# A change to a kernel

A Trainium2 kernel in Tile for eight cores. Each change is traced through the code before it is run; then its result is given, and at the end why.

## The inputs

From the reference program:

~~~python
kernel_name = 'mk_conv_seq_d1_conv_nchw512_3166ad'
_drawn_inputs = setup_float32
def setup_float32(seed: int = 0):
    np.random.seed(seed)
    _w = jnp.asarray
    def _rec_inputs():
        import jax
        import jax.numpy as jnp
        _gk = jax.random.key(0)
        x = 7.22e-05 + 1 * jax.random.normal(jax.random.fold_in(_gk, 1), (16, 512, 32, 32), jnp.float32)
        return x
    x = _rec_inputs()
    def _L0_conv_setup():
        import jax, jax.numpy as jnp
        import numpy as np
        import math
        C = 512
        G = 32
        EPS = 1e-05
        def _group_norm(x, gamma, beta):
            b, c, h, w = x.shape
            xg = x.reshape(b, G, c // G * h * w)
            mu = jnp.mean(xg, axis=-1, keepdims=True)
            var = jnp.var(xg, axis=-1, keepdims=True)
            xn = ((xg - mu) / jnp.sqrt(var + EPS)).reshape(b, c, h, w)
            return xn * gamma[None, :, None, None] + beta[None, :, None, None]
        key = jax.random.key(0)
        ks = jax.random.split(key, 7)
        B, H, W = (16, 32, 32)
        x = jax.random.normal(ks[0], (B, C, H, W), dtype=jnp.float32)
        gamma = jnp.ones((C,), dtype=jnp.float32)
        beta = jnp.zeros((C,), dtype=jnp.float32)
        fan = 1.0 / math.sqrt(C)
        qkv_w = jax.random.uniform(ks[1], (3 * C, C), minval=-fan, maxval=fan, dtype=jnp.float32)
        qkv_b = jax.random.uniform(ks[2], (3 * C,), minval=-fan, maxval=fan, dtype=jnp.float32)
        proj_w = jax.random.uniform(ks[3], (C, C), minval=-fan, maxval=fan, dtype=jnp.float32)
        proj_b = jax.random.uniform(ks[4], (C,), minval=-fan, maxval=fan, dtype=jnp.float32)
        return {'x': x, 'gamma': gamma, 'beta': beta, 'qkv_w': qkv_w, 'qkv_b': qkv_b, 'proj_w': proj_w, 'proj_b': proj_b}
    _L0_conv_all = _L0_conv_setup()
    _L0_conv_in = {k: v for k, v in _L0_conv_all.items() if k in ('gamma', 'beta', 'qkv_w', 'qkv_b', 'proj_w', 'proj_b', )}
    del _L0_conv_all
    return {
        "x": x,
        "L0_conv_gamma": _L0_conv_in["gamma"],
        "L0_conv_beta": _L0_conv_in["beta"],
        "L0_conv_qkv_w": _L0_conv_in["qkv_w"],
        "L0_conv_qkv_b": _L0_conv_in["qkv_b"],
        "L0_conv_proj_w": _L0_conv_in["proj_w"],
        "L0_conv_proj_b": _L0_conv_in["proj_b"],
    }
def setup_float32(seed=0):
    import zlib
    import numpy as np
    out = dict(_drawn_inputs(seed))
    spreads = {'L0_conv_gamma': (1.0, 0.6), 'L0_conv_beta': (0.0, 0.1)}
    factors = {'L0_conv_qkv_b': 3.791}
    for name, (base, spread) in spreads.items():
        noise = np.random.default_rng([zlib.crc32(name.encode()), seed]).standard_normal(out[name].shape)
        drawn = base * np.exp(spread * noise) if base else spread * noise
        out[name] = jnp.asarray(drawn.astype(out[name].dtype))
    for name, factor in factors.items():
        out[name] = (out[name] * factor).astype(out[name].dtype)
    return out
def setup_inputs():
    return {k: jnp.asarray(v).astype(jnp.bfloat16) for k, v in setup_float32(0).items()}
~~~

## The kernel

This version passes the check below.

~~~python
import math
from concourse import mybir, bass
from concourse.libnrt import PhysicalAddress, logical_to_physical_core_id, get_dma_mask_from_physical
ET = mybir.EngineType
AF = mybir.ActivationFunctionType
ALU = mybir.AluOpType
AX = mybir.AxisListType
BF = mybir.dt.bfloat16
F32 = mybir.dt.float32
I32 = mybir.dt.int32
SCALE = 1.0 / math.sqrt(512.0)
EPS = 1e-5
LOG_SUM_MAX = 30.0
def input_shard_spec():
    core = ("core_a", "core_b", "hbm")
    return {
        "x": (core, None, None, None),
        "L0_conv_proj_w": (core, None),
        "L0_conv_proj_b": (core,),
    }
def kernel(tc, ins, outs):
    nc = tc.nc
    out = outs[0]
    x = ins["x"]
    qkv_w, qkv_b = ins["L0_conv_qkv_w"], ins["L0_conv_qkv_b"]
    proj_w, proj_b = ins["L0_conv_proj_w"], ins["L0_conv_proj_b"]
    gamma, beta = ins["L0_conv_gamma"], ins["L0_conv_beta"]
    xr = x[:, :, :, :].rearrange("b (k p) h w -> b p k (h w)", p=128)
    own = out[:, :, :, :].rearrange("(r b) (k p) h w -> b k p r (h w)", p=128, b=2)
    wr = qkv_w[:, :].rearrange("(t k p) c -> t p k c", p=128, t=3)
    br = qkv_b[:].rearrange("(t k p) -> t p k", p=128, t=3)
    from contextlib import ExitStack
    with ExitStack() as es:
        sb = lambda name, bufs: es.enter_context(tc.sbuf_pool(name=name, bufs=bufs))
        const, wp, act2, act1, pp, pq, work, st = (
            sb("const", 1), sb("wp", 1), sb("act2", 2), sb("act1", 1), sb("pp", 2), sb("pq", 2),
            sb("work", 2), sb("st", 8))
        ps_s = es.enter_context(tc.psum_pool(name="ps_s", bufs=2))
        ps_m = es.enter_context(tc.psum_pool(name="ps_m", bufs=3))
        ps_t = es.enter_context(tc.psum_pool(name="ps_t", bufs=1))
        lands = [[const.tile([128, 7, 512], BF, name=f"land{h}{j}") for j in range(4)] for h in range(2)]
        land_aps = [l[:] for hl in lands for l in hl]
        every = const.tile([128, 8, 320], BF, name="every")
        group = [list(range(8))]
        xs = [const.tile([128, 4, 1024], BF, name=f"x{b}") for b in range(2)]
        wqk = wp.tile([128, 4, 2, 512], BF, name="wqk")
        wv = wp.tile([128, 4, 512], BF, name="wv")
        pw = wp.tile([64, 512], BF, name="pw")
        cols = const.tile([128, 4, 4], BF, name="cols")
        wqkr = qkv_w[:, :].rearrange("(t k p) c -> k p t c", p=128, t=3)
        for k in range(2):
            nc.sync.dma_start(out=xs[0][:, k], in_=xr[0][:, k])
        nc.sync.dma_start(out=cols[:, 0], in_=gamma[:].rearrange("(k p) -> p k", p=128))
        nc.sync.dma_start(out=wqk[:, 0], in_=wqkr[0][:, 0:2])
        nc.sync.dma_start(out=cols[:, 1], in_=beta[:].rearrange("(k p) -> p k", p=128))
        for k in range(1, 4):
            nc.sync.dma_start(out=wqk[:, k], in_=wqkr[k][:, 0:2])
        for k in range(2, 4):
            nc.sync.dma_start(out=xs[0][:, k], in_=xr[0][:, k])
        nc.sync.dma_start(out=wv[:], in_=wr[2])
        for k in range(0, 4, 2):
            nc.sync.dma_start(out=xs[1][:, k:k + 2], in_=xr[1][:, k:k + 2])
        for i in range(2):
            nc.gpsimd.dma_start(out=cols[:, 2 + i], in_=br[2 * i])
        nc.gpsimd.dma_start(out=pw[:], in_=proj_w[:, :])
        bprow = const.tile([1, 64], BF, name="bprow")
        nc.gpsimd.dma_start(out=bprow[:], in_=proj_b[:].rearrange("(o f) -> o f", o=1))
        ones = const.tile([128, 128], BF, name="ones")
        ident = const.tile([128, 128], BF, name="ident")
        grp = const.tile([128, 8, 16], F32, name="grp")
        mine = const.tile([128, 320], BF, name="mine")
        gmat = const.tile([128, 4, 512], BF, name="gmat")
        kq = const.tile([128, 4], F32, name="kq")
        mt = const.tile([128, 4, 512], BF, name="mt")
        crow = const.tile([128, 512], BF, name="crow")
        cvec = const.tile([128, 4], F32, name="cvec")
        warm = const.tile([128, 512], BF, name="warm")
        nc.vector.memset(warm[:], 0.0)
        nc.vector.memset(ones[:], 1.0)
        nc.vector.memset(grp[:], 1.0 / 16)
        nc.vector.memset(mine[:, 256:320], 0.0)
        nc.gpsimd.affine_select(out=grp[:], in_=grp[:], compare_op=ALU.is_ge, fill=0.0, base=0,
                                pattern=[[-16, 8], [0, 16]], channel_multiplier=1)
        nc.gpsimd.affine_select(out=grp[:], in_=grp[:], compare_op=ALU.is_ge, fill=0.0, base=15,
                                pattern=[[16, 8], [0, 16]], channel_multiplier=-1)
        nc.gpsimd.affine_select(out=ident[:], in_=ones[:], compare_op=ALU.is_equal, fill=0.0, base=0,
                                pattern=[[-1, 128]], channel_multiplier=1)
        def stats_chunk(b, k, bn, mv, halves=2):
            for j in range(halves):
                nc.vector.bn_stats(out=bn[:, k, j], in_=xs[b][:, k, j * 512:(j + 1) * 512])
            nc.vector.bn_aggr(out=mv[:, k], in_=bn[:, k, 0:halves])
        def stats_sums(b, k, lo, acc):
            junk = work.tile([128, 1024], BF, name="junk")[:, lo:1024]
            src = xs[b][:, k, lo:1024]
            nc.scalar.activation(out=junk, in_=src, func=AF.Copy, scale=1.0 / 1024, accum_out=acc[:, 0:1])
            yield
            nc.scalar.activation(out=junk, in_=src, func=AF.Square, scale=1.0 / 32, accum_out=acc[:, 1:2])
        def moments(mv, ex, ks):
            nc.vector.tensor_tensor(out=ex[:, ks, 1], in0=mv[:, ks, 0], in1=mv[:, ks, 0], op=ALU.mult)
            nc.vector.tensor_copy(ex[:, ks, 0], mv[:, ks, 0])
            nc.vector.tensor_tensor(out=ex[:, ks, 1], in0=ex[:, ks, 1], in1=mv[:, ks, 1], op=ALU.add)
        groups = grp[:].rearrange("p a b -> p (a b)")
        def group_means(ex, ks):
            w = ks.stop - ks.start
            pg = ps_t.tile([128, 4, 2], F32, name="small")[:, 0:w]
            nc.tensor.matmul(pg, lhsT=groups, rhs=ex[:, ks], start=True, stop=True)
            var = work.tile([128, 4], F32, name="var")[:, 0:w]
            nc.scalar.activation(out=var, in_=pg[:, :, 0], func=AF.Square)
            return pg, var
        def affine_begin(gs, var):
            nc.vector.tensor_tensor(out=var, in0=gs[:, :, 1], in1=var, op=ALU.subtract)
            nc.vector.tensor_scalar(out=var, in0=var, scalar1=0.0, scalar2=EPS, op0=ALU.max, op1=ALU.add)
            nc.scalar.activation(out=var, in_=var, func=AF.Ln)
            nc.scalar.activation(out=var, in_=var, func=AF.Exp, scale=-0.5)
        def affine(ex, d, bv, ks):
            means = group_means(ex, ks)
            affine_begin(*means)
            affine_end(*means, d, bv, ks)
        def affine_end(gs, var, d, bv, ks):
            nc.vector.tensor_tensor(out=d[:, ks], in0=cols[:, 0, ks], in1=var, op=ALU.mult)
            nc.vector.tensor_tensor(out=bv[:, ks], in0=gs[:, :, 0], in1=d[:, ks], op=ALU.mult)
            nc.vector.tensor_tensor(out=bv[:, ks], in0=cols[:, 1, ks], in1=bv[:, ks], op=ALU.subtract)
        def normalize(b, ht, k, d, bv, eng=None):
            (eng or nc.vector).tensor_scalar(out=ht[:, k], in0=xs[b][:, k], scalar1=d[:, k:k + 1], scalar2=bv[:, k:k + 1],
                                    op0=ALU.mult, op1=ALU.add)
        def evac(i, dst, src):
            if i % 2:
                nc.vector.tensor_copy(dst, src)
            else:
                nc.scalar.copy(out=dst, in_=src)
        def u_step(ht, pu, n, c2, c1):
            nc.tensor.matmul(pu, lhsT=gmat[:, c1, c2 * 128:(c2 + 1) * 128], rhs=ht[:, c1, n * 512:(n + 1) * 512],
                             start=(c1 == 0), stop=(c1 == 3))
        def u_out(u, pu, n, c2):
            dst = u[:, c2, n * 512:(n + 1) * 512]
            if c2 % 2:
                nc.vector.tensor_scalar(out=dst, in0=pu, scalar1=kq[:, c2:c2 + 1], scalar2=None, op0=ALU.add)
            else:
                nc.scalar.activation(out=dst, in_=pu, func=AF.Identity, bias=kq[:, c2:c2 + 1], scale=1.0)
        def project_u(ht, u, n, c2):
            pu = ps_m.tile([128, 512], F32, name="mm")[:]
            for c1 in range(4):
                u_step(ht, pu, n, c2, c1)
            u_out(u, pu, n, c2)
        def v_mm(ht, m):
            pv = ps_m.tile([128, 512], F32, name="mm")
            for c in range(4):
                nc.tensor.matmul(pv[:], lhsT=ht[:, c, m * 128:(m + 1) * 128], rhs=mt[:, c], start=(c == 0), stop=(c == 3))
            return pv
        def project_v(ht, v, m):
            pv = v_mm(ht, m)
            evac(m, v[:, m], pv[:])
        class Span:
            def __init__(self, ht, u, n0, w):
                self.ht, self.u, self.n0, self.w = ht, u, n0, w
                self.p = (pp if w == 512 else pq).tile([128, 8, w], BF, name=f"p{w}")
                self.q = work.tile([128, 2, w], BF, name=f"q{w}")
            def pair(self, j, between=None, add=True):
                n0, w = self.n0, self.w
                s = ps_s.tile([128, 2, 512], F32, name="s")
                for i in range(2):
                    m = 2 * j + i
                    for c in range(4):
                        if between and (i, c) == (1, 2):
                            between()
                        nc.tensor.matmul(s[:, i, 0:w], lhsT=self.ht[:, c, m * 128:(m + 1) * 128],
                                         rhs=self.u[:, c, n0:n0 + w], start=(c == 0), stop=(c == 3))
                nc.scalar.activation(out=self.p[:, 2 * j:2 * j + 2], in_=s[:, :, 0:w], func=AF.Exp, scale=SCALE)
                if add:
                    self.add(j)
            def add(self, j):
                q, p = self.q, self.p
                if j == 3 and self.w < 512:
                    return
                nc.vector.tensor_tensor(out=q[:, 1 if j else 0], in0=p[:, 2 * j], in1=p[:, 2 * j + 1], op=ALU.add)
                if j:
                    nc.vector.tensor_tensor(out=q[:, 0], in0=q[:, 0], in1=q[:, 1], op=ALU.add)
            def sums(self):
                lp = ps_t.tile([128, 512], F32, name="small")[:, 0:self.w]
                parts = [self.q[:, 0]] + ([self.p[:, 6], self.p[:, 7]] if self.w < 512 else [])
                for i, part in enumerate(parts):
                    nc.tensor.matmul(lp, lhsT=ones[:], rhs=part, start=(i == 0), stop=(i == len(parts) - 1))
                nc.scalar.activation(out=self.ln, in_=lp, func=AF.Ln)
                nc.scalar.activation(out=self.linv, in_=self.ln, func=AF.Exp, scale=-1.0)
            def total(self):
                self.ln = work.tile([128, 512], F32, name="ln")[:, 0:self.w]
                self.linv = work.tile([128, 512], F32, name="linv")[:, 0:self.w]
                self.sums()
            def largest(self, ext):
                nc.vector.tensor_reduce(out=ext, in_=self.ln[0:1], axis=AX.X, op=ALU.max, apply_absolute_value=True)
            def check(self, ext):
                self.total()
                self.largest(ext)
            def redo(self):
                ht, u, p = self.ht, self.u, self.p
                for t in range(self.w // 128):
                    n0 = self.n0 + t * 128
                    def scores(i):
                        s = ps_t.tile([128, 512], F32, name="small")
                        for c in range(4):
                            nc.tensor.matmul(s[:], lhsT=u[:, c, n0:n0 + 128], rhs=ht[:, c, i * 512:(i + 1) * 512],
                                             start=(c == 0), stop=(c == 3))
                        return s
                    mx = work.tile([128, 2], F32, name="mx")
                    for i in range(2):
                        nc.vector.tensor_reduce(out=mx[:, i:i + 1], in_=scores(i)[:], axis=AX.X, op=ALU.max)
                    nc.vector.tensor_tensor(out=mx[:, 0:1], in0=mx[:, 0:1], in1=mx[:, 1:2], op=ALU.max)
                    nc.vector.tensor_scalar(out=mx[:, 0:1], in0=mx[:, 0:1], scalar1=-SCALE, scalar2=None, op0=ALU.mult)
                    pn = work.tile([128, 1024], BF, name="junk")
                    for i in range(2):
                        nc.scalar.activation(out=pn[:, i * 512:(i + 1) * 512], in_=scores(i)[:], func=AF.Exp, scale=SCALE,
                                             bias=mx[:, 0:1])
                    for m in range(8):
                        tp = ps_t.tile([128, 128], BF, name="small")
                        nc.tensor.transpose(tp[:], pn[:, m * 128:(m + 1) * 128], ident[:])
                        nc.vector.tensor_copy(p[:, m, t * 128:(t + 1) * 128], tp[:])
                for j in range(4):
                    self.add(j)
                self.sums()
        def raise_flag(ext):
            flag = work.tile([1, 1], I32, name="flag")
            nc.vector.tensor_scalar(out=flag[:], in0=ext, scalar1=LOG_SUM_MAX, scalar2=None, op0=ALU.is_gt)
            return flag
        def guard(flag, span, again=()):
            rv = nc.values_load(flag[0:1, 0:1], engines=(ET.PE, ET.Activation, ET.DVE), min_val=0, max_val=1)
            with tc.If(rv > 0):
                span.redo()
                for v, ob, po in again:
                    av_mm(span, v, ob, po)
        def open_collective(n):
            return tc.collective(replica_groups=group, shared_outs=land_aps, sems=n, alternate_barrier_sems=True)
        def send(cc, sem, land, first, b, span, ob, o):
            dst = own[b, ob][:, :, span.n0:span.n0 + span.w]
            for arm in tc.SwitchCoreId([ET.Pool, ET.SP], n=256):
                base = arm.logical - arm.logical % 8
                rank = arm.logical % 8
                phys = lambda r: logical_to_physical_core_id(base + r, arm.node_id_4)
                t = PhysicalAddress.from_phys(phys(0), node_id=arm.node_id_4)
                if rank:
                    cc.remote_dma(land[:, rank - 1], o, remote_sem=sem, pid=t.pnc, routing_id=t.rid,
                                  dma_engine_mask=get_dma_mask_from_physical(arm.pa.phys, t.phys))
                else:
                    if first:
                        cc.wait_entry_barrier(synchronizes=land_aps)
                    tot = sum(get_dma_mask_from_physical(phys(r), t.phys).bit_count() for r in range(1, 8))
                    cc.wait_inc(sem, tot, acquire=[land])
                    nc.sync.dma_start(out=dst[:, 0], in_=o)
                    nc.sync.dma_start(out=dst[:, 1:8], in_=land)
        def av_mm(span, v, ob, po, ms=range(8)):
            for m in ms:
                nc.tensor.matmul(po, lhsT=v[:, m, ob * 128:(ob + 1) * 128], rhs=span.p[:, m],
                                 start=(m == 0), stop=(m == 7))
        def av_out(cc, b, span, ob, po):
            n0, w = span.n0, span.w
            t = work.tile([128, 512], F32, name="t")[:, 0:w]
            nc.vector.tensor_tensor(out=t, in0=po, in1=span.linv, op=ALU.mult)
            o = st.tile([128, 512], BF, name="o")[:, 0:w]
            nc.vector.scalar_tensor_tensor(out=o, in0=t, scalar=cvec[:, ob:ob + 1], in1=xs[b][:, ob, n0:n0 + w],
                                           op0=ALU.add, op1=ALU.add)
            if w == 512:
                k, land = n0 // 512 * 4 + ob, lands[n0 // 512][ob][:]
            else:
                k = n0 // 256 * 4 - 4 + ob
                land = lands[1][k // 2 - 2][:].rearrange("p r (a f) -> p a r f", a=2)[:, k % 2]
            send(cc, cc.sems[k], land, k == 0, b, span, ob, o)
        def attend(cc, b, span, v, ob):
            po = ps_m.tile([128, 512], F32, name="mm")[:, 0:span.w]
            av_mm(span, v, ob, po)
            av_out(cc, b, span, ob, po)
        with tc.manual_schedule(engines={ET.PE, ET.Activation, ET.DVE}):
            nc.scalar.preload_act_table_set("natural_log_exp_and_others")
            wps = ps_m.tile([128, 512], F32, name="mm")
            for _ in range(9):
                nc.tensor.matmul(wps[:], lhsT=warm[:, 0:128], rhs=warm[:], start=True, stop=True)
            mv = work.tile([128, 4, 2], F32, name="mv")
            bn = work.tile([128, 4, 2, 6], F32, name="bn")
            acc = work.tile([128, 2, 2], F32, name="acc")
            ex = work.tile([128, 4, 2], F32, name="ex")
            d = work.tile([128, 4], F32, name="d")
            bv = work.tile([128, 4], F32, name="bv")
            gps = [ps_s.tile([128, 2, 512], F32, name="s") for _ in range(2)]
            h0 = act2.tile([128, 4, 1024], BF, name="h")
            def gram(o):
                for c in range(4):
                    nc.tensor.matmul(gps[c // 2][:, c % 2], lhsT=wqk[:, o, 0, c * 128:(c + 1) * 128], rhs=wqk[:, o, 1],
                                     start=(o == 0), stop=(o == 3))
            def gram_out(c):
                nc.scalar.copy(out=gmat[:, c], in_=gps[c // 2][:, c % 2])
            for _ in stats_sums(0, 0, 0, acc[:, 0]):
                pass
            stats_chunk(0, 1, bn, mv)
            nc.vector.tensor_copy(ex[:, 0], acc[:, 0])
            moments(mv, ex, slice(1, 2))
            gram(0)
            affine(ex, d, bv, slice(0, 2))
            for o in range(1, 4):
                gram(o)
            for c in range(4):
                gram_out(c)
            normalize(0, h0, 0, d, bv)
            normalize(0, h0, 1, d, bv, nc.gpsimd)
            stats_chunk(0, 2, bn, mv)
            moments(mv, ex, slice(2, 3))
            stats_chunk(0, 3, bn, mv, 1)
            u0 = act1.tile([128, 4, 1024], BF, name="u")
            wide = []
            pus = [ps_m.tile([128, 512], F32, name="mm")[:] for _ in range(3)]
            for c1 in range(4):
                for k in range(7):
                    if (c1, k) == (0, 5):
                        means = group_means(ex, slice(2, 3))
                        sums = stats_sums(0, 3, 512, acc[:, 1])
                        next(sums)
                        affine_begin(*means)
                        moments(mv, ex, slice(3, 4))
                        next(sums, None)
                        affine_end(*means, d, bv, slice(2, 3))
                        normalize(0, h0, 2, d, bv)
                        nc.vector.scalar_tensor_tensor(out=ex[:, 3], in0=ex[:, 3], scalar=0.5, in1=acc[:, 1], op0=ALU.mult,
                                                       op1=ALU.add)
                    if (c1, k) == (2, 1):
                        affine(ex, d, bv, slice(3, 4))
                        normalize(0, h0, 3, d, bv)
                    if (c1, k) == (3, 0):
                        kqp = ps_t.tile([128, 4], F32, name="small")
                        for c in range(4):
                            for o in range(4):
                                nc.tensor.matmul(kqp[:, c:c + 1], lhsT=wqk[:, o, 1, c * 128:(c + 1) * 128], rhs=cols[:, 2, o:o + 1],
                                                 start=(o == 0), stop=(o == 3))
                        nc.vector.tensor_copy(kq[:], kqp[:])
                    if k == len(pus):
                        wide.append(ps_s.tile([128, 2, 512], F32, name="s"))
                        pus += [wide[-1][:, 0], wide[-1][:, 1]]
                    u_step(h0, pus[k], k // 4, k % 4, c1)
            for k in range(7):
                u_out(u0, pus[k], k // 4, k % 4)
            project_u(h0, u0, 1, 3)
            pwT = wp.tile([128, 4, 64], BF, name="pwT")
            tps = ps_t.tile([128, 4, 64], BF, name="small")
            for k in range(4):
                nc.tensor.transpose(tps[:, k], pw[:, k * 128:(k + 1) * 128], ident[:64, :64])
            nc.vector.tensor_copy(pwT[:], tps[:])
            mv = work.tile([128, 4, 2], F32, name="mv")
            bn = work.tile([128, 4, 2, 6], F32, name="bn")
            ext = work.tile([1, 2], F32, name="ext")
            a0 = Span(h0, u0, 0, 512)
            a0.pair(0)
            stats_chunk(1, 0, bn, mv)
            mps = ps_m.tile([128, 4, 64], F32, name="mm")
            for c in range(4):
                for o in range(4):
                    nc.tensor.matmul(mps[:, c], lhsT=wv[:, o, c * 128:(c + 1) * 128], rhs=pwT[:, o],
                                     start=(o == 0), stop=(o == 3))
            rps = ps_t.tile([1, 64], F32, name="small")
            for o in range(4):
                nc.tensor.matmul(rps[:], lhsT=cols[:, 3, o:o + 1], rhs=pwT[:, o], start=(o == 0), stop=(o == 3))
            nc.vector.tensor_copy(mine[:, 0:256], mps[:].rearrange("p a b -> p (a b)"))
            nc.vector.tensor_tensor(out=mine[0:1, 256:320], in0=rps[:], in1=bprow[:], op=ALU.add)
            with tc.collective(replica_groups=group, shared_outs=[every[:]], sems=1, alternate_barrier_sems=True) as cc:
                inc = cc.remote_dma_broadcast_einops(every[:], mine[:], remote_sem=cc.sems[0], repeat="R p f -> S p R f")
                cc.wait_inc(cc.sems[0], inc, acquire=[every[:]])
            stats_chunk(1, 1, bn, mv)
            a0.pair(1)
            stats_chunk(1, 2, bn, mv)
            a0.pair(2)
            stats_chunk(1, 3, bn, mv)
            a0.pair(3)
            ex = work.tile([128, 4, 2], F32, name="ex")
            moments(mv, ex, slice(0, 4))
            d = work.tile([128, 4], F32, name="d")
            bv = work.tile([128, 4], F32, name="bv")
            h1 = act2.tile([128, 4, 1024], BF, name="h")
            a1 = Span(h0, u0, 512, 512)
            a1.pair(0)
            a1.pair(1, lambda: affine(ex, d, bv, slice(0, 4)))
            for k in range(4):
                nc.vector.tensor_copy(mt[:, k].rearrange("p (r f) -> p r f", r=8), every[:, :, k * 64:(k + 1) * 64])
            normalize(1, h1, 0, d, bv)
            normalize(1, h1, 1, d, bv)
            a1.pair(2)
            a0.check(ext[:, 0:1])
            flag = raise_flag(ext[:, 0:1])
            normalize(1, h1, 2, d, bv)
            a1.pair(3)
            nc.vector.tensor_copy(crow[:].rearrange("p (r f) -> p r f", r=8), every[:, :, 256:320])
            v0 = act1.tile([128, 8, 512], BF, name="v")
            for m in range(2):
                project_v(h0, v0, m)
            guard(flag, a0)
            project_v(h0, v0, 2)
            normalize(1, h1, 3, d, bv)
            a1.check(ext[:, 1:2])
            flag = raise_flag(ext[:, 1:2])
            for m in range(3, 5):
                project_v(h0, v0, m)
            cps = ps_t.tile([128, 4], F32, name="small")
            for k in range(4):
                nc.tensor.matmul(cps[:, k:k + 1], lhsT=crow[:, k * 128:(k + 1) * 128], rhs=ones[:, 0:1], start=True,
                                 stop=True)
            nc.vector.tensor_copy(cvec[:], cps[:])
            for m in range(5, 7):
                project_v(h0, v0, m)
            pv = v_mm(h0, 7)
            guard(flag, a1)
            evac(7, v0[:, 7], pv[:])
            u1 = act1.tile([128, 4, 1024], BF, name="u")
            with open_collective(8) as cc:
                for n in range(2):
                    for c2 in range(4):
                        project_u(h1, u1, n, c2)
                        if c2 % 2:
                            attend(cc, 0, a0, v0, 2 * n + c2 // 2)
                b0 = Span(h1, u1, 0, 512)
                for j in range(4):
                    attend(cc, 0, a1, v0, j)
                    b0.pair(j)
            v1 = act1.tile([128, 8, 512], BF, name="v")
            ext = work.tile([1, 2], F32, name="ext")
            for m in range(3):
                project_v(h1, v1, m)
            b0.check(ext[:, 0:1])
            flag = raise_flag(ext[:, 0:1])
            for m in range(3, 7):
                project_v(h1, v1, m)
            pv = v_mm(h1, 7)
            guard(flag, b0)
            evac(7, v1[:, 7], pv[:])
            with open_collective(12) as cc:
                b1, b2 = Span(h1, u1, 512, 256), Span(h1, u1, 768, 256)
                ext = work.tile([1, 2], F32, name="ext")
                attend(cc, 1, b0, v1, 0)
                attend(cc, 1, b0, v1, 1)
                b1.pair(0)
                b1.pair(1)
                attend(cc, 1, b0, v1, 2)
                b1.pair(2)
                b1.pair(3)
                po = ps_m.tile([128, 512], F32, name="mm")
                av_mm(b0, v1, 3, po[:], range(4))
                b1.check(ext[:, 0:1])
                flag = raise_flag(ext[:, 0:1])
                av_mm(b0, v1, 3, po[:], range(4, 8))
                av_out(cc, 1, b0, 3, po[:])
                po = ps_m.tile([128, 512], F32, name="mm")[:, 0:256]
                av_mm(b1, v1, 0, po)
                b2.pair(0, add=False)
                guard(flag, b1, again=[(v1, 0, po)])
                av_out(cc, 1, b1, 0, po)
                b2.add(0)
                b2.pair(1)
                attend(cc, 1, b1, v1, 1)
                b2.pair(2)
                b2.pair(3)
                attend(cc, 1, b1, v1, 2)
                po = ps_m.tile([128, 512], F32, name="mm")[:, 0:256]
                b2.check(ext[:, 1:2])
                flag = raise_flag(ext[:, 1:2])
                av_mm(b1, v1, 3, po)
                av_out(cc, 1, b1, 3, po)
                po = ps_m.tile([128, 512], F32, name="mm")[:, 0:256]
                av_mm(b2, v1, 0, po)
                guard(flag, b2, again=[(v1, 0, po)])
                av_out(cc, 1, b2, 0, po)
                for ob in range(1, 4):
                    attend(cc, 1, b2, v1, ob)
~~~

## The check

Each version is built for the chip and then run in the instruction-level simulator with its race detector on. The run must end, and the outputs must be finite and agree with the reference within bounds. A version can fail by a data race, a semaphore race, a deadlock, NaN or inf, wrong values, a read of memory that it has not written, or a refusal by the build. The simulator fills memory that was never written with NaN and refuses most reads of bytes that still belong to an earlier tile. Tile gives a tile its slot at its first write; tiles of one tag take their slots in the order in which the code first writes them, while other ready work may be reordered; a deadlock over slots is found when the kernel is built.

## Change 1, to the kernel above

~~~diff
--- before.py
+++ after.py
@@ -100,9 +100,9 @@
             nc.vector.tensor_copy(ex[:, ks, 0], mv[:, ks, 0])
             nc.vector.tensor_tensor(out=ex[:, ks, 1], in0=ex[:, ks, 1], in1=mv[:, ks, 1], op=ALU.add)
         groups = grp[:].rearrange("p a b -> p (a b)")
-        def group_means(ex, ks):
+        def group_means(ex, ks, pool=ps_t, name="small"):
             w = ks.stop - ks.start
-            pg = ps_t.tile([128, 4, 2], F32, name="small")[:, 0:w]
+            pg = pool.tile([128, 4, 2], F32, name=name)[:, 0:w]
             nc.tensor.matmul(pg, lhsT=groups, rhs=ex[:, ks], start=True, stop=True)
             var = work.tile([128, 4], F32, name="var")[:, 0:w]
             nc.scalar.activation(out=var, in_=pg[:, :, 0], func=AF.Square)
@@ -115,9 +115,11 @@
         def affine(ex, d, bv, ks):
             means = group_means(ex, ks)
             affine_begin(*means)
-            affine_end(*means, d, bv, ks)
+            for _ in affine_end(*means, d, bv, ks):
+                pass
         def affine_end(gs, var, d, bv, ks):
             nc.vector.tensor_tensor(out=d[:, ks], in0=cols[:, 0, ks], in1=var, op=ALU.mult)
+            yield
             nc.vector.tensor_tensor(out=bv[:, ks], in0=gs[:, :, 0], in1=d[:, ks], op=ALU.mult)
             nc.vector.tensor_tensor(out=bv[:, ks], in0=cols[:, 1, ks], in1=bv[:, ks], op=ALU.subtract)
         def normalize(b, ht, k, d, bv, eng=None):
@@ -307,19 +309,25 @@
             pus = [ps_m.tile([128, 512], F32, name="mm")[:] for _ in range(3)]
             for c1 in range(4):
                 for k in range(7):
-                    if (c1, k) == (0, 5):
-                        means = group_means(ex, slice(2, 3))
+                    if (c1, k) == (1, 0):
                         sums = stats_sums(0, 3, 512, acc[:, 1])
                         next(sums)
-                        affine_begin(*means)
+                        mean2 = group_means(ex, slice(2, 3))
+                        next(sums, None)
+                        affine_begin(*mean2)
                         moments(mv, ex, slice(3, 4))
-                        next(sums, None)
-                        affine_end(*means, d, bv, slice(2, 3))
-                        normalize(0, h0, 2, d, bv)
                         nc.vector.scalar_tensor_tensor(out=ex[:, 3], in0=ex[:, 3], scalar=0.5, in1=acc[:, 1], op0=ALU.mult,
                                                        op1=ALU.add)
-                    if (c1, k) == (2, 1):
-                        affine(ex, d, bv, slice(3, 4))
+                    if (c1, k) == (1, 5):
+                        mean3 = group_means(ex, slice(3, 4))
+                        end2 = affine_end(*mean2, d, bv, slice(2, 3))
+                        next(end2)
+                        affine_begin(*mean3)
+                        for _ in end2:
+                            pass
+                        normalize(0, h0, 2, d, bv)
+                        for _ in affine_end(*mean3, d, bv, slice(3, 4)):
+                            pass
                         normalize(0, h0, 3, d, bv)
                     if (c1, k) == (3, 0):
                         kqp = ps_t.tile([128, 4], F32, name="small")
~~~

### Trace

**Step 1. The hunks in order.**
- Hunk 1: `group_means` gains `pool=ps_t, name="small"`. The PSUM tile `pg` now comes from `pool` under `name`.
- Hunk 2: `affine_end` becomes a generator with one `yield` after the write of `d[:, ks]`. `affine` drains it with a `for`.
- Hunk 3a: the block at `(c1, k) == (0, 5)` moves to `(1, 0)`. Both `stats_sums` activations are issued around `mean2`, and chunk 2's `affine_end` and `normalize` leave the block.
- Hunk 3b: the block at `(2, 1)` moves to `(1, 5)`. It issues `mean3`, the first part of `end2`, `affine_begin(*mean3)`, the rest of `end2`, `normalize` of chunk 2, then the end and `normalize` of chunk 3. It touches tag `small` (PSUM, one slot), tag `var` (two slots), `ex`, `d`, `bv`, `h0`.

**Step 2. Hunk 1: which pool do the calls use?**
Three calls exist: `group_means(ex, ks)` in `affine`, `group_means(ex, slice(2, 3))` and `group_means(ex, slice(3, 4))`. None passes `pool` or `name`. Every `pg` is therefore still a `ps_t` tile named `small`, from `tc.psum_pool(name="ps_t", bufs=1)`. The new parameters change nothing on their own. The single slot matters for step 6.

**Step 3. Hunk 2: is any generator left undrained?**
A generator body runs only when iterated. `affine` iterates it to the end. `end2` gets `next(end2)`, which issues the write of `d[:, 2:3]`, and later `for _ in end2`, which issues the two `bv` operations. The chunk 3 call is wrapped in a `for`. Every `affine_end` body is issued in full, and no call of it remains as a bare statement. `*mean2` unpacks `pg` and `var`, which match `gs, var`.

**Step 4. Hunk 3a: the data at (1, 0).**
Does `mean2` read written bytes? `ex[:, 2]` comes from `moments(mv, ex, slice(2, 3))`, ahead of the loop. It reads `mv[:, 2]` from `stats_chunk(0, 2, bn, mv)`. That holds.

`sums` issues the Copy into `acc[:, 1, 0:1]` at the first `next`, and the Square into `acc[:, 1, 1:2]` at `next(sums, None)`. The `scalar_tensor_tensor` reads `acc[:, 1]` after both, and `ex[:, 3]` after `moments(mv, ex, slice(3, 4))`. `mv[:, 3]` comes from `stats_chunk(0, 3, bn, mv, 1)`. The writers all come first, and dependency tracking orders ACT against DVE.

**Step 5. Does h0 arrive before its readers?**
`u_step(h0, pus[k], k // 4, k % 4, c1)` reads `ht[:, c1, ...]`. Trips with c1 = 0 and 1 read `h0[:, 0]` and `h0[:, 1]`, normalized before the loop. The first trip of c1 = 2 is (2, 0). `normalize(0, h0, 2, d, bv)` is issued at (1, 5), five matmuls into c1 = 1, so it precedes that trip. `h0[:, 3]` is also normalized at (1, 5), and first read at (3, 0). Neither read precedes its write in code order.

The accumulators: `pus` fills to seven at k = 3 and k = 5 of c1 = 0, with three `ps_m` banks and two `ps_s` tiles of two banks each. With `ps_t` that makes eight banks, all in use at (1, 5).

**Step 6. Hunk 3b: can pg3 get its slot?**
The question is when pg2, the tile of `mean2`, is released. Its accessors are:
1. the PE matmul in `group_means`, at (1, 0);
2. the ACT Square reading `pg[:, :, 0]`, at (1, 0);
3. the DVE subtract in `affine_begin(*mean2)` reading `gs[:, :, 1]`, at (1, 0);
4. the DVE multiply in `affine_end` reading `gs[:, :, 0]`, after the `yield`.

At (1, 5) the code order is:
- `mean3 = group_means(ex, slice(3, 4))`: the PE matmul first-writes pg3, tag `small`, one slot. It needs pg2 released, hence accessor 4 done. The ACT Square of pg3 follows.
- `next(end2)`: DVE writes only `d[:, 2:3]`. It reads `cols` and `var`, not pg2.
- `affine_begin(*mean3)`: a DVE subtract with `in0=gs[:, :, 1]` of pg3 and `in1=var` of chunk 3. It needs the matmul and the Square.
- `for _ in end2`: only here is accessor 4 issued on DVE.

So accessor 4 sits behind the `affine_begin(*mean3)` subtract on the same engine.

**Step 7. Could the scheduler move accessor 4 ahead?**
This region is inside `with tc.manual_schedule(engines={ET.PE, ET.Activation, ET.DVE})`, so DVE keeps the written order. The Trainium skill, on the PSUM page, calls the VectorE queue strict FIFO, so a blocked subtract holds back what follows it.

The cycle is: pg3 matmul (PE) → release of pg2 → multiply `bv` (DVE) → queued behind subtract of chunk 3 (DVE) → pg3 matmul. Nothing outside breaks it: `ps_t` has `bufs=1`, and no other tag or pool is used for either tile. No instruction of this cycle is a DMA, so no DMA timing enters.

Does the passing code show the difference? There `affine_end(*means, ...)` was issued in the (0, 5) block, so all accessors of the chunk 2 tile preceded the next `small` tile at (2, 1). The split removes exactly that order.

**Step 8. Remaining places.**
Tag `var` in `work` has two slots, so chunk 2's and chunk 3's `var` fit together. The previous `var`, from `affine` on chunks 0 and 1, has its last read in code that precedes the loop. `junk` has two slots, and its tiles in `stats_sums` are written and never read. At (3, 0), `kqp` takes the `small` slot after pg3's last read, in order. No second cycle appears. New operands keep the engine and memory kinds of the old code: DVE still reads one PSUM tensor per instruction.

**Step 9. Weighing.**
The moved data flow is sound, but two tiles of the one-slot tag `small` must be live together, and the older one's last read is queued on DVE behind the younger one's first DVE read. This holds on every schedule, since the order is fixed by hand. The forecast is a deadlock over the slot, found as the kernel is built, before any value is computed.

Verdict before the run: it deadlocks (chance of passing: 3 in 100).

### Result

The version deadlocked.

~~~text
concourse.bass_interp.DeadlockException: Deadlock detected!
Tile small_283 (needed by I-284, InstMatmult from kernel.py::106) is waiting for a slot of tag 'small' (without tag= or offset=, a tile's tag is its name) of pool 'ps_t' (bufs=1); all of that tag's slots are held by small_265.
If the tiles on a line above must be live at the same time, raise bufs= for their tag or give some of them another tag.
Core 0, ins I-286, InstActivation from kernel.py::108 deadlocked waiting for instruction I-284, InstMatmult from kernel.py::106 to complete in instruction I-286
Core 0, ins I-288, InstTensorTensor from kernel.py::111 deadlocked waiting for instruction I-284, InstMatmult from kernel.py::106 to complete in instruction I-288
Core 0, ins I-288, InstTensorTensor from kernel.py::111 deadlocked waiting for instruction I-286, InstActivation from kernel.py::108 to complete in instruction I-288
Core 0, ins I-289, InstTensorScalarPtr from kernel.py::112 deadlocked waiting for instruction I-288, InstTensorTensor from kernel.py::111 to complete in instruction I-289
Core 0, ins I-290, InstActivation from kernel.py::113 deadlocked waiting for instruction I-289, InstTensorScalarPtr from kernel.py::112 to complete in instruction I-290
Core 0, ins I-290, InstActivation from kernel.py::113 deadlocked waiting for instruction I-286, InstActivation from kernel.py::108 to start in instruction I-290
Core 0, ins I-291, InstActivation from kernel.py::114 deadlocked waiting for instruction I-290, InstActivation from kernel.py::113 to complete in instruction I-291
Core 0, ins I-292, InstTensorTensor from kernel.py::123 deadlocked waiting for instruction I-289, InstTensorScalarPtr from kernel.py::112 to start in instruction I-292
Core 0, ins I-293, InstTensorTensor from kernel.py::124 deadlocked waiting for instruction I-292, InstTensorTensor from kernel.py::123 to complete in instruction I-293
Core 0, ins I-294, InstTensorScalarPtr from kernel.py::126 
~~~

## Trying a fix

Step 6 found this fault. `small_283` is its pg3, needed by matmul I-284, and `small_265` is pg2. I-288 is the chunk 3 subtract queued ahead of pg2's last read. The repair must put that read before both; the eight banks are full, so reordering avoids a second slot.

~~~diff
--- before.py
+++ after.py
@@ -320,10 +320,10 @@
                                                        op1=ALU.add)
                     if (c1, k) == (1, 5):
-                        mean3 = group_means(ex, slice(3, 4))
                         end2 = affine_end(*mean2, d, bv, slice(2, 3))
                         next(end2)
-                        affine_begin(*mean3)
                         for _ in end2:
                             pass
+                        mean3 = group_means(ex, slice(3, 4))
+                        affine_begin(*mean3)
                         normalize(0, h0, 2, d, bv)
                         for _ in affine_end(*mean3, d, bv, slice(3, 4)):
~~~

All four accessors of pg2 now precede the first write of pg3, so its slot can be released without any work queued behind the chunk 3 subtract. The multiply needs only `d`, whose `var` was finished by activations issued at (1, 0). No tile or bank is added, and `var` still needs two slots. `normalize` of chunk 2 still precedes its first reader at (2, 0). A later fault hidden by the deadlock is the small remaining risk. Chance of passing: 95 in 100.

The patched version passed the check.

The pass confirms that the order cures the fault, with the moved blocks kept; the patched version was not run on a chip. It gives up the interleaving at the `yield`: in the code, chunk 3's matmul now follows chunk 2's `bv` operations, and its slot waits for the multiply among them. "The repair must put that read before both" is too strong: copying the mean to SBUF at (1, 0) would also do. "`var` still needs two slots" is false: chunk 2's last read now precedes chunk 3's first write. "The multiply needs only `d`" is false too: it also reads `gs[:, :, 0]`, which chunk 2's matmul, issued at (1, 0), wrote.

## Why change 1 failed

The rule comes from the code and the message: a tag gives its slot to a new tile only after the old tile's last access, and the engines listed in `manual_schedule` keep written order.

In the passing kernel `affine_end(*means, d, bv, slice(2, 3))` was issued in the same block as its means, before the next `small` tile.

On a chip. The build stops while the instructions are being ordered, so no program exists and nothing reaches a chip.

The trace in hindsight. The forecast was right, by the right cause. Step 6 decided it by listing the accessors of the `mean2` tile, and Step 7 closed the ring. Recounted: 3 + 2 × 2 + 1 = 8 PSUM banks, and seven `pus` entries after k = 5, as Step 5 says.

Step 7's written order for DVE rested on the name `manual_schedule`, whose effect no printed line shows; I-292, the multiply that reads pg2 last, is reported as waiting for I-289, the DVE instruction after the chunk 3 subtract, to start, which supports it. The data flow of Steps 4 and 5 ran in the patched version, and its outputs agreed with the reference.

To carry over. When a helper is split so that another tile's work falls between its parts, list every remaining read of its PSUM tile. If the second tile shares a one-slot tag, each such read must be issued before any fixed-order instruction on the same engine that depends on the second tile's first write, and nothing that the read waits for may depend on that write either.
